# Convolution front end, latent attention with rotary keys, and routed LoRA layer

A Trainium2 kernel in raw Bass, and a series of changes to it. Each change is traced through the code, then its result is given.

The kernel works in stages: `weights_stage` and `token_phase` turn 16 batches into latents and a residual kept on chip, `attention_phase` adds 32 rounds of attention to the residual, and `ffn_phase` adds a routed low-rank layer and stores the result. Operands are split into fp16 high and low parts: the scalar engine writes the high part, the vector engine writes the low part, and the tensor engine multiplies the pairs into PSUM. Each engine runs its own program, and counting semaphores such as `ht_done`, `ht_hi` and `ht_lo` order them. `pipeline` unrolls the first and last batches in Python and loops over the middle ones, while guards of the form `ok(lag)` decide whether a step has a batch, `i - lag`, to serve. In `attention_phase` every loop trip of `rounds` builds `Round` objects that hold the register values of the previous, current and next round.

## The inputs

The reference program's inputs, by name, type and shape:

~~~text
x: float32 [16, 64, 2048]
L0_tok_conv_in_w: float32 [128, 64, 7]
L0_tok_dw_w: float32 [128, 1, 5]
L0_tok_dw_b: float32 [128]
L0_tok_pw_w: float32 [128, 128, 1]
L0_tok_gn1_w: float32 [128]
L0_tok_gn1_b: float32 [128]
L0_tok_gn2_w: float32 [128]
L0_tok_gn2_b: float32 [128]
L0_attn_w_qa: float32 [1024, 384]
L0_attn_g_qa: float32 [384]
L0_attn_w_qb: float32 [384, 6144]
L0_attn_w_kva: float32 [1024, 192]
L0_attn_g_kva: float32 [128]
L0_attn_w_kvb: float32 [128, 8192]
L0_attn_w_o: float32 [4096, 1024]
L0_ffn_W_base: float32 [1024, 1024]
L0_ffn_b_base: float32 [1024]
L0_ffn_W_router: float32 [8, 1024]
L0_ffn_A: float32 [8, 16, 1024]
L0_ffn_B: float32 [8, 1024, 16]
~~~

## The kernel

This version passes the check below. Parts that the changes do not touch are left out, as marked.

~~~python
from contextlib import ExitStack
import concourse.bass as bass
from concourse import mybir
F32 = mybir.dt.float32
F16 = mybir.dt.float16
I32 = mybir.dt.int32
ALU = mybir.AluOpType
ACT = mybir.ActivationFunctionType
AX = mybir.AxisListType
B, CI, T, CH = 16, 64, 2048, 128
TAPS, PAD, DW_TAPS, DW_PAD = 7, 3, 5, 2
PAIRS = (TAPS + 1) // 2
D = T // 2
P = 128
KT = D // P
QR, KVR, RD, NH = 384, 128, 64, 32
QT = QR // P
QK = RD + 128
TOK = B * CH
CHUNK = 512
HEADS = 4
GROUPS = NH // HEADS
QUAD = 4
ROUNDS = GROUPS * (B // QUAD)
RAW_Q, RAW_K, RAW_V, RAW_O, RAW_R = 0, QR, QR + P, QR + 2 * P, QR + 2 * P + D
RAW = RAW_R + QT * RD
NE, RANK = 8, 16
HA = NE * RANK + NE
GN_EPS, LN_EPS, RMS_EPS = 1e-5, 1e-5, 1e-6
LORA_SCALE = 2.0
RSQRT_MAGIC = float(0x5F3759DF)
SENTINEL = -3.0e38
X_S, CW_S = 2.0**4, 2.0**8
DW_S, PW_S = 2.0**6, 2.0**8
LN_S, AW_S = 2.0**8, 2.0**8
QC_S, KC_S = 2.0**6, 2.0**6
KR_S, QRO_S = 2.0**7, 2.0**7
WP_S, WR_S, M_S = 2.0**9, 2.0**8, 2.0**10
QP_S = QC_S * WP_S / 2.0**7
PR_S = 2.0**12
O_S = 2.0**8
HW_S, LB_S = 2.0**8, 2.0**8
assert QP_S * KC_S == KR_S * QRO_S
assert HW_S * LB_S == LN_S * AW_S
def pipeline(eng, body, first, lags, steady, unroll=2):
    assert steady >= max(lags)
    lo, hi = steady, B + min(lags)
    hi -= (hi - lo) % unroll
    for i in range(first, lo):
        body(i, i % 2, lambda lag, i=i: 0 <= i - lag < B)
    with eng.Fori(lo, hi - unroll + 1, unroll) as r:
        for u in range(unroll):
            body(r + u if u else r, (lo + u) % 2, lambda lag: True)
    for i in range(hi, B + max(lags)):
        body(i, i % 2, lambda lag, i=i: 0 <= i - lag < B)
def newton_rsqrt(pool, link, y, v, t):
    link(pool.tensor_scalar(y.bitcast(I32), v.bitcast(I32), -0.5, RSQRT_MAGIC, ALU.mult, ALU.add))
    for _ in range(3):
        link(pool.tensor_tensor(t, y, y, ALU.mult))
        link(pool.tensor_tensor(t, t, v, ALU.mult))
        link(pool.tensor_scalar(t, t, -0.5, 1.5, ALU.mult, ALU.add))
        link(pool.tensor_tensor(y, y, t, ALU.mult))
RSQRT_LINKS = 13
def wait_apart(eng, passed, *waits):
    for sem, value in waits:
        eng.wait_ge(sem, value)
    eng.sem_inc(passed, 1)
class Chain:
    def __init__(self, eng, sem, batch, per, passed=None):
        self.eng, self.sem, self.base, self.per, self.n = eng, sem, batch * per, per, 0
        self.passed = passed
    def __call__(self, ins):
        self.n += 1
        assert self.n <= self.per
        ins.then_inc(self.sem, 1)
        if self.n < self.per:
            if self.passed:
                wait_apart(self.eng, self.passed, (self.sem, self.base + self.n))
            else:
                self.eng.wait_ge(self.sem, self.base + self.n)
def weights_stage(nc, keep, wc_d, wqk_d, pw_d, rows_d, params_d, consts_d):
    with ExitStack() as ctx:
        raw_c = ctx.enter_context(nc.sbuf_tensor("raw_c", [P, PAIRS * CH], F32))
        raw_qk = ctx.enter_context(nc.sbuf_tensor("raw_qk", [P, KT * (QR + KVR + RD)], F32))
        raw_pw = ctx.enter_context(nc.sbuf_tensor("raw_pw", [P, CH], F32))
        loaded = [ctx.enter_context(nc.semaphore(f"w_loaded{i}")) for i in range(6)]
        high = ctx.enter_context(nc.semaphore("w_high"))
        low = ctx.enter_context(nc.semaphore("w_low"))
        ident_done = ctx.enter_context(nc.semaphore("ident_done"))
        fills = ctx.enter_context(nc.semaphore("fills"))
        block = ctx.enter_context(nc.Block())
        splits = [
            (raw_c[:, :], keep["wc_h"][:, :], keep["wc_l"][:, :], CW_S),
            (raw_pw[:, :], keep["pw_h"][:, :], keep["pw_l"][:, :], PW_S),
            (raw_qk[:, :], keep["wqk_h"][:, :], keep["wqk_l"][:, :], AW_S),
        ]
        @block.sync
        def _(sp):
            sp.dma_start(raw_c[:, :], wc_d).then_inc(loaded[0], 16)
            sp.dma_start(raw_pw[:, :], pw_d).then_inc(loaded[1], 16)
            sp.dma_start(raw_qk[:, :], wqk_d).then_inc(loaded[2], 16)
            sp.dma_start(keep["consts"][:, :], consts_d).then_inc(loaded[3], 16)
            sp.dma_start(keep["params"][:, :], params_d).then_inc(loaded[4], 16)
            sp.dma_start(keep["gains"][:, :], rows_d.partition_broadcast(P)).then_inc(loaded[5], 16)
            sp.wait_ge(loaded[4], 16)
            sp.wait_ge(loaded[5], 16)
        @block.scalar
        def _(act):
            for n, (raw, h, _, s) in enumerate(splits):
                act.wait_ge(loaded[n], 16)
                act.activation(h, raw, ACT.Copy, scale=s).then_inc(high, 1)
            act.wait_ge(loaded[3], 16)
            act.activation(keep["ident_h"][:, :], keep["consts"][:, 0:P], ACT.Copy).then_inc(ident_done, 1)
        @block.vector
        def _(dve):
            dve.memset(keep["mean_mat"][:, :], 1.0 / P).then_inc(fills, 1)
            for n, (raw, h, l, s) in enumerate(splits):
                dve.wait_ge(high, n + 1)
                dve.scalar_tensor_tensor(out=l, in0=raw, scalar=s, in1=h, op0=ALU.mult,
                                         op1=ALU.subtract).then_inc(low, 1)
            dve.wait_ge(low, len(splits))
def token_phase(nc, keep, x_d):
    XW = T + 2 * PAD
    with ExitStack() as ctx:
        def sb(name, shape, dt=F32):
            return ctx.enter_context(nc.sbuf_tensor(name, shape, dt))
        def pb(name):
            return ctx.enter_context(nc.psum_tensor(name, [P, CHUNK], F32))
        def sem(name):
            return ctx.enter_context(nc.semaphore(name))
# ... lines 131 to 161 left out
        COEF = RSQRT_LINKS + 6
        COEF3 = RSQRT_LINKS + 3
        NRM = RSQRT_LINKS + 5
# ... lines 165 to 174 left out
        def _(sp):
            def load(b):
                sp.dma_start(x_f[0:CI, PAD:PAD + T], x_d[bass.ds(b, 1), :, :].rearrange("a c t -> (a c) t")
                             ).then_inc(x_loaded, 16)
                sp.dma_start(x_f[CI:P, PAD - 1:PAD - 1 + T],
                             x_d[bass.ds(b, 1), :, :].rearrange("a c t -> (a c) t")).then_inc(x_loaded, 16)
            sp.wait_ge(zeroed_x, 1)
            load(0)
            with sp.Fori(1, B) as b:
                sp.wait_ge(x_hi, b)
                sp.wait_ge(x_lo, b)
                load(b)
        @block.scalar
        def _(act):
            def body(i, p, ok):
                def copy_y1(c):
                    act.wait_ge(conv_done, i * 4 + c + 1)
                    act.activation(y1[p][:, c * CHUNK:(c + 1) * CHUNK], conv_ps[c % 2][:, :], ACT.Copy
                                   ).then_inc(y1_copied, 1)
                if ok(0):
                    copy_y1(0)
                if ok(-1):
                    act.wait_ge(x_loaded, i * 32 + 64)
                    if not isinstance(i, int) or i >= 1:
                        act.wait_ge(conv_done, i * 4)
                    act.activation(x_h[1 - p][:, :], x_f[:, :], ACT.Copy, scale=X_S).then_inc(x_hi, 1)
                if ok(4):
                    b = i - 4
                    act.wait_ge(tail1_done, b + 1)
                    act.activation(keep["qct_h"][:, :, bass.ds(b * P, P)],
                                   turn_ps[:, 0:QR].rearrange("p (k n) -> p k n", k=QT),
                                   ACT.Copy, scale=QC_S).then_inc(t1_hi, 1)
                    act.activation(keep["kct_h"][:, bass.ds(b * P, P)], turn_ps[:, QR:QR + P],
                                   ACT.Copy, scale=KC_S).then_inc(t1_hi, 1)
                    act.activation(keep["kc_h"][:, bass.ds(b * P, P)], k_n[:, :], ACT.Copy, scale=KC_S
                                   ).then_inc(kc_hi, 1)
                if ok(0):
                    copy_y1(1)
                if ok(4):
                    b = i - 4
                    act.wait_ge(tail2_done, b + 1)
                    act.activation(keep["kr_h"][:, bass.ds(b * P, P)], turn_ps[:, 0:P], ACT.Copy,
                                   scale=KR_S / (LN_S * AW_S)).then_inc(t2_hi, 1)
                if ok(1):
                    b = i - 1
# ... lines 220 to 222 left out
                    act.activation(g1[:, DW_PAD:DW_PAD + T], y1[1 - p][:, :], ACT.Gelu, bias=c1[:, 1:2],
                                   scale=c1[:, 0:1]).then_inc(gelu1_done, 1)
                if ok(0):
                    copy_y1(2)
                def hidden_high(hf):
                    b = i - 3
                    act.wait_ge(ht_done, b * 2 + hf + 1)
                    if hf == 0 and (not isinstance(i, int) or b >= 1):
                        act.wait_ge(proj_done, b)
                    act.activation(ht_h[:, hf * CHUNK:(hf + 1) * CHUNK], turn_ps[:, :], ACT.Copy,
                                   scale=LN_S).then_inc(ht_hi, 1)
                if ok(3):
                    hidden_high(0)
                if ok(2):
                    b = i - 2
                    act.wait_ge(coef2, b * COEF + COEF)
                    for hf in range(2):
                        act.activation(resid[:, bass.ds(b * D + hf * CHUNK, CHUNK)], pw_ps[hf][:, :],
                                       ACT.Gelu, bias=c2[:, 1:2], scale=c2[:, 0:1]).then_inc(gelu2_done, 1)
                if ok(0):
                    copy_y1(3)
                if ok(1):
                    b = i - 1
                    act.wait_ge(dw_step, b * DW_TAPS + DW_TAPS)
                    if not isinstance(i, int) or b >= 1:
                        act.wait_ge(pw_done, b * 2)
                    act.activation(dw_h[:, :], dw[:, :], ACT.Copy, scale=DW_S).then_inc(dw_hi, 1)
                if ok(2):
                    b = i - 2
                    act.wait_ge(coef3, b * COEF3 + COEF3)
                    if not isinstance(i, int) or b >= 1:
                        act.wait_ge(ht_done, b * 2)
                    act.activation(hid[:, :], resid[:, bass.ds(b * D, D)], ACT.Identity, bias=c3[:, 1:2],
                                   scale=c3[:, 0:1]).then_inc(hid_done, 1)
                if ok(3):
                    hidden_high(1)
# ... lines 259 to 273 left out
            def groupnorm(b, sem_c, out, s, v, s_in, eps, gain):
                wait_apart(pool, pool_passed, (s_in, b + 1))
                link = Chain(pool, sem_c, b, COEF, pool_passed)
                mean, sq, y, t = s[:, 0:1], s[:, 1:2], v[:, 2:3], v[:, 3:4]
                var = v[:, 0:1]
                link(pool.tensor_tensor(var, mean, mean, ALU.mult))
                link(pool.tensor_tensor(var, sq, var, ALU.subtract))
                link(pool.tensor_scalar(var, var, 0.0, eps, ALU.max, ALU.add))
                newton_rsqrt(pool, link, y, var, t)
                link(pool.tensor_tensor(out[:, 0:1], y, params[:, gain:gain + 1], ALU.mult))
                link(pool.tensor_tensor(t, mean, out[:, 0:1], ALU.mult))
                link(pool.tensor_tensor(out[:, 1:2], params[:, gain + 1:gain + 2], t, ALU.subtract))
# ... lines 286 to 320 left out
        def _(dve):
            dve.memset(x_f[:, :], 0.0).then_inc(zeroed_x, 1)
            def body(i, p, ok):
# ... lines 324 to 335 left out
                def stats1(c):
                    dve.wait_ge(y1_copied, i * 4 + c + 1)
                    dve.bn_stats(bn1[:, c, :], y1[p][:, c * CHUNK:(c + 1) * CHUNK]).then_inc(bn1_done, 1)
                def low(out, src, scale, high, done):
                    dve.scalar_tensor_tensor(out=out, in0=src, scalar=scale, in1=high, op0=ALU.mult,
                                             op1=ALU.subtract).then_inc(done, 1)
# ... lines 342 to 371 left out
                def hidden_low(hf):
                    b = i - 3
                    dve.wait_ge(ht_hi, b * 2 + hf + 1)
                    sl = slice(hf * CHUNK, (hf + 1) * CHUNK)
                    low(ht_l[:, sl], turn_ps[:, :], LN_S, ht_h[:, sl], ht_lo)
# ... lines 377 to 422 left out
                if ok(3):
# ... lines 424 to 437 left out
                    HR = RD // 2
# ... lines 439 to 452 left out
        def _(pe):
            def body(i, p, ok):
                later = not isinstance(i, int)
                def conv(c):
# ... lines 457 to 461 left out
                    for w, x in ((wc_h, x_h), (wc_l, x_h), (wc_h, x_l)):
                        for m in range(PAIRS):
# ... lines 464 to 466 left out
                            n += 1
                    last.then_inc(conv_done, 1)
                def turn_hidden(hf):
                    b = i - 3
                    if hf == 0:
                        pe.wait_ge(hid_done, b + 1)
                        if later or b >= 1:
                            pe.wait_ge(t2_lo, b)
                            pe.wait_ge(ht_lo, b * 2)
                    else:
                        pe.wait_ge(ht_lo, b * 2 + 1)
                    for k in range(4):
                        last = pe.transpose(turn_ps[:, k * P:(k + 1) * P],
                                            hid[:, (4 * hf + k) * P:(4 * hf + k + 1) * P], ident)
                    last.then_inc(ht_done, 1)
                if ok(0):
                    conv(0)
# ... lines 484 to 490 left out
                if ok(4):
                    b = i - 4
                    pe.wait_ge(qn_done, b + 1)
                    pe.wait_ge(kn_done, b + 1)
                    pe.wait_ge(ht_lo, b * 2 + 2)
                    for k in range(QT):
                        pe.transpose(turn_ps[:, k * P:(k + 1) * P], q_n[:, k * P:(k + 1) * P], ident)
                    pe.transpose(turn_ps[:, QR:QR + P], k_n[:, :], ident).then_inc(tail1_done, 1)
                if ok(0):
                    conv(1)
                if ok(4):
                    b = i - 4
                    pe.wait_ge(kr_step, b * 5 + 5)
                    pe.wait_ge(t1_lo, b * 2 + 2)
                    pe.transpose(turn_ps[:, 0:P], kr2[:, :], ident).then_inc(tail2_done, 1)
                if ok(2):
                    b = i - 2
# ... lines 508 to 531 left out
                if ok(3):
# ... lines 533 to 538 left out
                    for k in range(KT):
                        if k % 4 == 0:
                            pe.wait_ge(ht_lo, b * 2 + k // 4 + 1)
                        for n, (h, w) in enumerate(((ht_h, wqk_h), (ht_h, wqk_l), (ht_l, wqk_h))):
                            lhs = h[:, k * P:(k + 1) * P]
                            first, end = k == 0 and n == 0, k == KT - 1 and n == 2
                            pe.matmul(q_ps[:, 0:QR], lhs, w[:, k, 0:QR], start=first, stop=end)
                            last = pe.matmul(kv_ps[:, 0:KVR + RD], lhs, w[:, k, QR:QR + KVR + RD],
                                             start=first, stop=end)
                    last.then_inc(proj_done, 1)
            pipeline(pe, body, 0, [0, 1, 2, 3, 4], 4)
def fresh(eng, value, most):
    if isinstance(value, int):
        return value
    register = eng.alloc_register(None)
    eng.reg_mov(register, value)
    return eng.snap(register, min_val=0, max_val=most)
class Round:
    def __init__(self, eng, t):
        nq = B // QUAD
        self.t = t
        self.known = isinstance(t, int)
        self.slot = fresh(eng, t * QUAD, ROUNDS * QUAD)
        self.group = fresh(eng, t // nq, GROUPS)
        self.side = fresh(eng, (t // nq) % 2, 1)
        self.tok = fresh(eng, (t % nq) * (QUAD * P), (nq - 1) * QUAD * P)
        self.half = fresh(eng, (t % 2) * (HEADS * CHUNK), HEADS * CHUNK)
        self.place = fresh(eng, t % HEADS, HEADS - 1)
def attention_phase(nc, keep, heads_d):
    with ExitStack() as ctx:
        def sb(name, shape, dt=F32):
            return ctx.enter_context(nc.sbuf_tensor(name, shape, dt))
        def pb(name, dt=F32):
            return ctx.enter_context(nc.psum_tensor(name, [P, CHUNK], dt))
        def sem(name):
            return ctx.enter_context(nc.semaphore(name))
        raw = sb("raw", [P, RAW])
# ... lines 576 to 598 left out
        EXP_SCALE = QK ** -0.5 / (QP_S * KC_S)
        block = ctx.enter_context(nc.Block())
        def rounds(eng, start, body):
            def run(t, more):
                body(Round(eng, t - 1) if not isinstance(t, int) or t else None, Round(eng, t),
                     Round(eng, t + 1) if not isinstance(t, int) or t < ROUNDS - 1 else None, more)
            start()
            run(0, True)
            with eng.Fori(1, ROUNDS - HEADS) as t:
                run(t, True)
            with eng.Fori(ROUNDS - HEADS, ROUNDS - 1) as t:
                run(t, False)
            run(ROUNDS - 1, False)
        @block.sync
        def _(sp):
            def load(h):
                sp.dma_start(raw[:, :], heads_d[bass.ds(h, 1), :, :].rearrange("a p n -> (a p) n")
                             ).then_inc(raw_loaded, 16)
            load(0)
            with sp.Fori(1, NH) as h:
                sp.wait_ge(prod_done, h * 3)
                sp.wait_ge(wr_lo, h)
                load(h)
        @block.scalar
        def _(act):
            def high(out, src, scale, done):
                act.activation(out, src, ACT.Copy, scale=scale).then_inc(done, 1)
            def prod_high(h, sd, k, part, fresh):
                act.wait_ge(prod_done, h * 3 + part + 1)
                if part == 0:
# ... lines 629 to 639 left out
            def query_high(r, j):
                act.wait_ge(qp_done, r.slot + (j + 1))
                if not r.known or r.t >= 2:
                    act.wait_ge(s_done, r.slot - 4)
                high(qp_h[:, bass.ds(r.half + j * CHUNK, CHUNK)], qp_ps[:, :],
                     QP_S / (QC_S * WP_S), qp_hi)
            def rope_high(s):
                act.wait_ge(rot_step, s * 4 + 4)
                if not isinstance(s, int) or s >= 1:
                    act.wait_ge(zt_done, s)
                high(z[:, :, 0:RD], rz[:, :, :], QRO_S / (QC_S * WR_S), z_hi)
            def rope_copy(s):
                act.wait_ge(zt_done, s + 1)
                if not isinstance(s, int) or s >= 1:
                    act.wait_ge(s_done, s)
                act.activation(zt[:, :, :].rearrange("p h n -> p (h n)"), zt_ps[:, :], ACT.Copy
                               ).then_inc(zt_copied, 1)
            def start():
                for h in range(HEADS):
                    for part in range(3):
                        prod_high(h, 0, h, part, True)
                rope_high(0)
                rope_copy(0)
                for j in range(HEADS):
                    query_high(Round(act, 0), j)
# ... lines 665 to 692 left out
        def _(dve):
            def low(out, src, scale, high, done):
                dve.scalar_tensor_tensor(out=out, in0=src, scalar=scale, in1=high, op0=ALU.mult,
                                         op1=ALU.subtract).then_inc(done, 1)
# ... lines 697 to 711 left out
            def query_low(r, j):
                dve.wait_ge(qp_hi, r.slot + (j + 1))
                at = bass.ds(r.half + j * CHUNK, CHUNK)
                low(qp_l[:, at], qp_ps[:, :], QP_S / (QC_S * WP_S), qp_h[:, at], qp_lo)
            HR = RD // 2
# ... lines 717 to 731 left out
            def rope_low(s):
                dve.wait_ge(z_hi, s + 1)
                low(z[:, :, RD:2 * RD], rz[:, :, :], QRO_S / (QC_S * WR_S), z[:, :, 0:RD], z_lo)
            def add_out(r, j, hf):
                dve.wait_ge(out_done, r.slot * 2 + (j * 2 + hf + 1))
                at = bass.ds(r.tok * (D // P) + (j * D + hf * CHUNK), CHUNK)
                dve.scalar_tensor_tensor(out=resid[:, at], in0=out_ps[hf][:, :], scalar=1.0 / (O_S * M_S),
                                         in1=resid[:, at], op0=ALU.mult, op1=ALU.add).then_inc(out_added, 1)
            def start():
                for h in range(HEADS):
                    for part in range(3):
                        prod_low(h, 0, h, part)
                rotate(0)
                rope_low(0)
                for j in range(HEADS):
                    query_low(Round(dve, 0), j)
            def body(before, now, after, more):
                for j in range(QUAD):
# ... lines 750 to 754 left out
                    if before or j:
                        dve.wait_ge(exp_done, s * 4)
                    dve.tensor_scalar(nmx[:, :], mx[:, :], -EXP_SCALE, None, ALU.mult).then_inc(max_step, 1)
                    if after or j < QUAD - 1:
                        rotate(s + 1)
# ... lines 760 to 781 left out
                if not after:
                    for hf in range(2):
                        add_out(now, QUAD - 1, hf)
                    dve.wait_ge(out_added, ROUNDS * 8)
            rounds(dve, start, body)
        @block.tensor
        def _(pe):
            def products(h, part):
# ... lines 790 to 796 left out
                else:
                    at = RAW_O + (part - 1) * CHUNK
                    last = pe.matmul(prod_ps[:, :], raw[:, RAW_V:RAW_V + P], raw[:, at:at + CHUNK],
                                     start=True, stop=True)
                last.then_inc(prod_done, 1)
            def queries(r, j):
                pe.wait_ge(prod_lo, r.group * (3 * HEADS) + (3 * j + 1))
                if not r.known or r.t or j:
                    pe.wait_ge(qp_lo, r.slot + j)
                side, tok = fresh(pe, r.side, 1), fresh(pe, r.tok, TOK - QUAD * P)
                n = 0
                for w, q in ((wp_h, qct_h), (wp_l, qct_h), (wp_h, qct_l)):
                    for k in range(QT):
                        last = pe.matmul(qp_ps[:, :],
                                         w[:, bass.ds(side, 1), k, j, :].rearrange("p a n -> p (a n)"),
                                         q[:, k, bass.ds(tok, CHUNK)], start=n == 0, stop=n == 3 * QT - 1)
                        n += 1
                last.then_inc(qp_done, 1)
            def rope(r, j):
                pe.wait_ge(wr_lo, r.group * HEADS + HEADS)
                if not r.known or r.t or j:
                    pe.wait_ge(rot_step, r.slot * 4 + (4 * j - 1))
                side, tok = fresh(pe, r.side, 1), fresh(pe, r.tok, TOK - QUAD * P)
                n = 0
                for q, w in ((qct_h, wr_h), (qct_h, wr_l), (qct_l, wr_h)):
                    for k in range(QT):
                        last = pe.matmul(rope_ps[:, 0:HEADS * RD], q[:, k, bass.ds(tok + j * P, P)],
                                         w[:, bass.ds(side, 1), k, :].rearrange("p a n -> p (a n)"),
                                         start=n == 0, stop=n == 3 * QT - 1)
                        n += 1
                last.then_inc(rope_done, 1)
            def turn_rope(s):
                pe.wait_ge(z_lo, s + 1)
                if not isinstance(s, int) or s >= 1:
                    pe.wait_ge(zt_copied, s)
                for h in range(HEADS):
                    last = pe.transpose(zt_ps[:, h * P:(h + 1) * P], z[:, h, :], ident_h[:, :])
                last.then_inc(zt_done, 1)
            def scores(r, j):
                pe.wait_ge(qp_lo, r.slot + 4)
                pe.wait_ge(zt_copied, r.slot + (j + 1))
                if not r.known or r.t or j:
                    pe.wait_ge(exp_done, r.slot * 4 + 4 * j)
                keys = bass.ds(fresh(pe, r.tok, TOK - QUAD * P) + j * P, P)
                half = fresh(pe, r.half, HEADS * CHUNK)
                for h in range(HEADS):
                    out = s_ps[:, h * P:(h + 1) * P]
                    q = bass.ds(half + (j * P + h * CHUNK), P)
                    pe.matmul(out, qp_h[:, q], kct_h[:, keys], start=True, stop=False)
                    pe.matmul(out, qp_h[:, q], kct_l[:, keys], start=False, stop=False)
                    pe.matmul(out, qp_l[:, q], kct_h[:, keys], start=False, stop=False)
                    pe.matmul(out, zt[:, h, :], kr_h[:, keys], start=False, stop=False)
                    last = pe.matmul(out, zt[:, h, :], kr_l[:, keys], start=False, stop=True)
                last.then_inc(s_done, 1)
            def outputs(r, j):
                pe.wait_ge(o_lo, r.slot + (j + 1))
                pe.wait_ge(prod_lo, r.group * (3 * HEADS) + 3 * HEADS)
                side = fresh(pe, r.side, 1)
                for hf in range(2):
                    if not r.known or r.t or j:
                        pe.wait_ge(out_added, r.slot * 2 + (j * 2 + hf - 1))
                    for h in range(HEADS):
                        at = bass.ds(side * (HEADS * D) + (h * D + hf * CHUNK), CHUNK)
                        pe.matmul(out_ps[hf][:, :], ot_h[:, h, :], m_h[:, at], start=h == 0, stop=False)
                        pe.matmul(out_ps[hf][:, :], ot_h[:, h, :], m_l[:, at], start=False, stop=False)
                        last = pe.matmul(out_ps[hf][:, :], ot_l[:, h, :], m_h[:, at], start=False,
                                         stop=h == HEADS - 1)
                    last.then_inc(out_done, 1)
            def start():
                for h in range(HEADS):
                    for part in range(3):
                        products(h, part)
                rope(Round(pe, 0), 0)
                turn_rope(0)
                for j in range(HEADS):
                    queries(Round(pe, 0), j)
            def body(before, now, after, more):
                for j in range(QUAD):
# ... lines 875 to 899 left out
                    pe.matmul(pt_ps[:, :], kc_l[:, at], pt_h[:, :], start=False, stop=False)
                    pe.matmul(pt_ps[:, :], kc_h[:, at], pt_l[:, :], start=False, stop=True).then_inc(av_done, 1)
                    if more and j < 3:
                        products(now.t + HEADS, j)
# ... lines 904 to 906 left out
def ffn_phase(nc, keep, wb_d, ha_d, lb_d, bias_d, out_d):
    with ExitStack() as ctx:
        def sb(name, shape, dt=F32):
            return ctx.enter_context(nc.sbuf_tensor(name, shape, dt))
        def pb(name):
            return ctx.enter_context(nc.psum_tensor(name, [P, CHUNK], F32))
        def sem(name):
            return ctx.enter_context(nc.semaphore(name))
# ... lines 915 to 944 left out
        COEF = RSQRT_LINKS + 3
        ROUTE = 12
        resid, ident = keep["resid"], keep["consts"][:, 0:P]
        UN = 1.0 / (LN_S * AW_S)
        block = ctx.enter_context(nc.Block())
        @block.sync
        def _(sp):
            sp.dma_start(raw_ha[:, :], ha_d).then_inc(small_loaded[0], 16)
            sp.dma_start(raw_lb[:, :], lb_d).then_inc(small_loaded[1], 16)
            sp.dma_start(bias[:, :], bias_d.partition_broadcast(P)).then_inc(small_loaded[2], 16)
            for k in range(KT):
                if k >= 2:
                    sp.wait_ge(split_lo, k - 1)
                sp.dma_start(stage[k % 2][:, :], wb_d[:, k, :]).then_inc(stage_loaded[k % 2], 16)
            def store(b, p):
                sp.wait_ge(result_done, b * 2 + 2)
                sp.dma_start(out_d[bass.ds(b, 1), :, :].rearrange("a p n -> (a p) n"), result[p][:, :]
                             ).then_inc(stored[p], 16)
# ... lines 963 to 968 left out
        def _(act):
# ... lines 970 to 972 left out
            act.wait_ge(small_loaded[1], 16)
            act.activation(lb_h[:, :], raw_lb[:, :], ACT.Copy, scale=LB_S).then_inc(small_hi, 1)
            for k in range(KT):
                act.wait_ge(stage_loaded[k % 2], 16 * (k // 2 + 1))
                act.activation(wb_h[:, k, :], stage[k % 2][:, :], ACT.Copy, scale=AW_S).then_inc(split_hi, 1)
            def body(i, p, ok):
                if ok(0):
                    act.wait_ge(route_step, i * ROUTE + 3)
                    act.activation(ex[:, :], logits[:, 0:NE], ACT.Exp, bias=nbest[:, 0:1], scale=UN
                                   ).then_inc(ex_done, 1)
                if ok(-1):
                    act.wait_ge(coef, i * COEF + 2 * COEF)
                    if not isinstance(i, int) or i >= 0:
                        act.wait_ge(ht_done, i * 2 + 2)
                    act.activation(hid[:, :], resid[:, bass.ds((i + 1) * D, D)], ACT.Identity,
                                   bias=cf[:, 1:2], scale=cf[:, 0:1]).then_inc(hid_done, 1)
                if ok(0):
                    act.wait_ge(hwt_done, i + 1)
                    if not isinstance(i, int) or i >= 1:
                        act.wait_ge(out_done, i * 2)
                    act.activation(hwt_h[:, :], hwt_ps[:, 0:P], ACT.Copy, scale=HW_S * UN).then_inc(hwt_hi, 1)
                if ok(-1):
                    for hf in range(2):
                        act.wait_ge(ht_done, i * 2 + hf + 3)
                        act.activation(ht_h[1 - p][:, hf * CHUNK:(hf + 1) * CHUNK], turn_ps[hf][:, :],
                                       ACT.Copy, scale=LN_S).then_inc(ht_hi, 1)
            pipeline(act, body, -1, [-1, 0], 2)
        @block.gpsimd
        def _(pool):
            def body(i, p, ok):
                if ok(0):
                    wait_apart(pool, pool_passed, (ln_step, i * 3 + 3))
                    link = Chain(pool, coef, i, COEF, pool_passed)
                    link(pool.tensor_scalar(v[:, 0:1], st[:, 1:2], LN_EPS, None, ALU.add))
                    newton_rsqrt(pool, link, cf[:, 0:1], v[:, 0:1], v[:, 1:2])
                    link(pool.tensor_scalar(v[:, 2:3], st[:, 0:1], -1.0, None, ALU.mult))
                    link(pool.tensor_tensor(cf[:, 1:2], v[:, 2:3], cf[:, 0:1], ALU.mult))
                    pool.wait_ge(hid_done, i + 1)
                    at = bass.ds(i * D, D)
                    pool.tensor_tensor(resid[:, at], resid[:, at], bias[:, :], ALU.add).then_inc(biased, 1)
            pool.wait_ge(small_loaded[2], 16)
            pipeline(pool, body, 0, [0], 2)
        @block.vector
        def _(dve):
            def low(out, src, scale, high, done):
                dve.scalar_tensor_tensor(out=out, in0=src, scalar=scale, in1=high, op0=ALU.mult,
                                         op1=ALU.subtract).then_inc(done, 1)
            dve.memset(logits[:, NE:], SENTINEL).then_inc(filled, 1)
            dve.memset(taken[:, :], SENTINEL).then_inc(filled, 1)
            def body(i, p, ok):
                later = not isinstance(i, int)
                if ok(-2):
                    if later or i >= -1:
                        dve.wait_ge(coef, (i + 2) * COEF)
                    for hf in range(2):
                        dve.bn_stats(bn[:, hf, :], resid[:, bass.ds((i + 2) * D + hf * CHUNK, CHUNK)]
                                     ).then_inc(ln_step, 1)
                    wait_apart(dve, dve_passed, (ln_step, (i + 2) * 3 + 2))
                    dve.bn_aggr(st[:, :], bn[:, :, :]).then_inc(ln_step, 1)
                if not later and i == -2:
                    low(ha_l[:, :, :].rearrange("p k n -> p (k n)"), raw_ha[:, :], AW_S,
                        ha_h[:, :, :].rearrange("p k n -> p (k n)"), small_lo)
                    low(lb_l[:, :], raw_lb[:, :], LB_S, lb_h[:, :], small_lo)
                    for k in range(KT):
                        dve.wait_ge(split_hi, k + 1)
                        low(wb_l[:, k, :], stage[k % 2][:, :], AW_S, wb_h[:, k, :], split_lo)
                if ok(0):
                    dve.wait_ge(ha_done, i + 1)
                    if later or i >= 1:
                        dve.wait_ge(ex_done, i)
                    link = Chain(dve, route_step, i, ROUTE, dve_passed)
                    link(dve.tensor_copy(logits[:, 0:NE], ha_ps[:, NE * RANK:HA]))
# ... lines 1045 to 1048 left out
                    link(dve.tensor_tensor(mask[:, :], left[:, 0:NE], logits[:, 0:NE], ALU.not_equal))
                    dve.wait_ge(ex_done, i + 1)
                    link(dve.tensor_tensor(wsel[:, :], ex[:, :], mask[:, :], ALU.mult))
                    link(dve.tensor_reduce(wsum[:, :], wsel[:, :], AX.X, ALU.add))
                    link(dve.reciprocal(wrec[:, :], wsum[:, :]))
                    link(dve.tensor_scalar(comb[:, :], wsel[:, :], wrec[:, 0:1], LORA_SCALE, ALU.mult, ALU.mult))
                    if later or i >= 1:
                        dve.wait_ge(hwt_done, i)
                    link(dve.tensor_tensor(hw[:, :, :],
                                           ha_ps[:, 0:NE * RANK].rearrange("p (e r) -> p e r", e=NE),
                                           comb[:, :, None].broadcast_to([P, NE, RANK]), ALU.mult))
                    dve.wait_ge(hwt_hi, i + 1)
                    link(dve.scalar_tensor_tensor(out=hwt_l[:, :], in0=hwt_ps[:, 0:P], scalar=HW_S * UN,
                                                  in1=hwt_h[:, :], op0=ALU.mult, op1=ALU.subtract))
                if ok(-1):
                    for hf in range(2):
                        dve.wait_ge(ht_hi, i * 2 + hf + 3)
                        sl = slice(hf * CHUNK, (hf + 1) * CHUNK)
                        low(ht_l[1 - p][:, sl], turn_ps[hf][:, :], LN_S, ht_h[1 - p][:, sl], ht_lo)
                if ok(0):
                    if later or i >= 2:
                        dve.wait_ge(stored[p], later_store(i, p))
                    dve.wait_ge(biased, i + 1)
                    for hf in range(2):
                        dve.wait_ge(out_done, i * 2 + hf + 1)
                        dve.scalar_tensor_tensor(out=result[p][:, hf * CHUNK:(hf + 1) * CHUNK],
                                                 in0=out_ps[p][hf][:, :], scalar=UN,
                                                 in1=resid[:, bass.ds(i * D + hf * CHUNK, CHUNK)],
                                                 op0=ALU.mult, op1=ALU.add).then_inc(result_done, 1)
            def later_store(i, p):
                return (i - p) * 8
# ... lines 1080 to 1083 left out
        def _(pe):
            def body(i, p, ok):
                later = not isinstance(i, int)
                if ok(0):
                    pe.wait_ge(ht_lo, i * 2 + 2)
                    if later or i >= 1:
                        pe.wait_ge(route_step, i * ROUTE - 1)
                    n = 0
                    for k in range(KT):
                        for h, w in ((ht_h, ha_h), (ht_h, ha_l), (ht_l, ha_h)):
                            last = pe.matmul(ha_ps[:, 0:HA], h[p][:, k * P:(k + 1) * P], w[:, k, :],
                                             start=n == 0, stop=n == 3 * KT - 1)
                            n += 1
                    last.then_inc(ha_done, 1)
                    if later or i >= 2:
                        pe.wait_ge(result_done, i * 2 - 2)
                    def base(hf):
                        for k in range(KT):
                            if not later and i == 0 and hf == 0:
                                pe.wait_ge(split_lo, k + 1)
                            for n, (h, w) in enumerate(((ht_h, wb_h), (ht_h, wb_l), (ht_l, wb_h))):
                                pe.matmul(out_ps[p][hf][:, :], h[p][:, k * P:(k + 1) * P],
                                          w[:, k, hf * CHUNK:(hf + 1) * CHUNK],
                                          start=k == 0 and n == 0, stop=False)
                    base(0)
                    pe.wait_ge(route_step, i * ROUTE + 11)
                    pe.transpose(hwt_ps[:, 0:P], hw[:, :, :].rearrange("p e r -> p (e r)"), ident
                                 ).then_inc(hwt_done, 1)
                    base(1)
                if ok(-1):
                    pe.wait_ge(hid_done, i + 2)
                    for hf in range(2):
                        if later or i >= 0:
                            pe.wait_ge(ht_lo, i * 2 + hf + 1)
                        for k in range(4):
                            last = pe.transpose(turn_ps[hf][:, k * P:(k + 1) * P],
                                                hid[:, (4 * hf + k) * P:(4 * hf + k + 1) * P], ident)
                        last.then_inc(ht_done, 1)
                if ok(0):
                    pe.wait_ge(route_step, i * ROUTE + 12)
                    for hf in range(2):
                        sl = slice(hf * CHUNK, (hf + 1) * CHUNK)
# ... lines 1126 to 1131 left out
def build(nc, x_d, wc_d, pw_d, wqk_d, rows_d, params_d, consts_d, heads_d, wb_d, ha_d, lb_d, bias_d, out_d):
    nc.disable_value_cache = True
    with ExitStack() as whole:
        def make(ctx, shapes):
            return {n: ctx.enter_context(nc.sbuf_tensor(n, list(s), dt)) for n, s, dt in shapes}
        keep = make(whole, [("resid", (P, B * D), F32), ("consts", (P, P + 2 * RD), F32),
                            ("ident_h", (P, P), F16), ("mean_mat", (P, P), F32)])
        with ExitStack() as first_two:
            latents = [("qct", (P, QT, TOK)), ("kct", (P, TOK)), ("kc", (P, TOK)), ("kr", (P, TOK))]
            keep.update(make(first_two, [(f"{n}_{part}", s, F16) for n, s in latents for part in "hl"]))
            with ExitStack() as first:
                keep.update(make(first, [
                    ("params", (P, 10), F32), ("gains", (P, QR + KVR), F32),
                    ("wc_h", (P, PAIRS * CH), F16), ("wc_l", (P, PAIRS * CH), F16),
                    ("pw_h", (P, CH), F16), ("pw_l", (P, CH), F16),
                    ("wqk_h", (P, KT * (QR + KVR + RD)), F16), ("wqk_l", (P, KT * (QR + KVR + RD)), F16)]))
                weights_stage(nc, keep, wc_d, wqk_d, pw_d, rows_d, params_d, consts_d)
                token_phase(nc, keep, x_d)
            nc.disable_value_cache = False
            attention_phase(nc, keep, heads_d)
            nc.disable_value_cache = True
        ffn_phase(nc, keep, wb_d, ha_d, lb_d, bias_d, out_d)
def rotary_tables(np):
    inv_freq = 1.0 / np.float32(10000.0) ** (np.arange(0, RD, 2, dtype=np.float32) / np.float32(RD))
    angles = np.outer(np.arange(CH, dtype=np.float32), inv_freq).astype(np.float32)
    c, s = np.cos(angles), np.sin(angles)
    return np.concatenate([c, c, -s, s], axis=1).astype(np.float32)
def kernel(**inputs):
    import numpy as np
    import concourse.bacc as bacc
# ... lines 1162 to 1187 left out
    args = [nc.dram_tensor(n, v.shape, mybir.dt.from_np(v.dtype), kind="ExternalInput").ap()
            for n, v in arrays.items()]
    args.append(nc.dram_tensor("tower_out", (B, CH, D), F32, kind="ExternalOutput").ap())
# ... lines 1191 to 1194 left out
~~~

## The check

Each version is built for the chip and then run in the instruction-level simulator with its race detector on. The run must end, and the outputs must be finite and agree with the reference within bounds. A version can fail by a data race (a PSUM bank conflict among them), a semaphore race, a deadlock, NaN or inf, wrong values, a read of memory that it has not written, or a refusal by the build. The simulator fills memory that was never written with NaN and refuses most reads of bytes that still belong to an earlier tile.

## Change 1, to the kernel above

~~~diff
--- before.py
+++ after.py
@@ -1060,12 +1060,6 @@
                     dve.wait_ge(hwt_hi, i + 1)
                     link(dve.scalar_tensor_tensor(out=hwt_l[:, :], in0=hwt_ps[:, 0:P], scalar=HW_S * UN,
                                                   in1=hwt_h[:, :], op0=ALU.mult, op1=ALU.subtract))
-                if ok(-1):
-                    for hf in range(2):
-                        dve.wait_ge(ht_hi, i * 2 + hf + 3)
-                        sl = slice(hf * CHUNK, (hf + 1) * CHUNK)
-                        low(ht_l[1 - p][:, sl], turn_ps[hf][:, :], LN_S, ht_h[1 - p][:, sl], ht_lo)
-                if ok(0):
                     if later or i >= 2:
                         dve.wait_ge(stored[p], later_store(i, p))
                     dve.wait_ge(biased, i + 1)
@@ -1147,9 +1141,7 @@
                     ("wqk_h", (P, KT * (QR + KVR + RD)), F16), ("wqk_l", (P, KT * (QR + KVR + RD)), F16)]))
                 weights_stage(nc, keep, wc_d, wqk_d, pw_d, rows_d, params_d, consts_d)
                 token_phase(nc, keep, x_d)
-            nc.disable_value_cache = False
             attention_phase(nc, keep, heads_d)
-            nc.disable_value_cache = True
         ffn_phase(nc, keep, wb_d, ha_d, lb_d, bias_d, out_d)
 def rotary_tables(np):
     inv_freq = 1.0 / np.float32(10000.0) ** (np.arange(0, RD, 2, dtype=np.float32) / np.float32(RD))
~~~

The change removes the `ht_l` split from the vector body of `ffn_phase`, joining the two `ok(0)` parts, and leaves `nc.disable_value_cache` at True through `attention_phase`. Two things are to be checked: whether `ht_l` is written and `ht_lo` reaches the counts that the tensor engine awaits, and whether `attention_phase` gets current register values, within each engine's registers, with the cache disabled.

The removed loop passed `ht_lo` to `low` as `done`: it wrote `ht_l` and raised `ht_lo` once per half, twice per batch. Without it the count stays 0, while the tensor engine still opens batch 0 with `pe.wait_ge(ht_lo, i * 2 + 2)`, a wait for 2. The `ha_ps` matmuls stand behind that wait, so `ha_done` stays 0 and the vector engine stops at `dve.wait_ge(ha_done, i + 1)`, ahead of its first `route_step` link.

The scalar engine has issued `hid` for batch 0 and opens `i` = 0 with a wait for `route_step` at 3, so `hid_done` stays 1. Gpsimd at `i` = 1 waits for `hid_done` at 2. All four engines are now parked. The unwritten `ht_l` is a second fault, but the matmuls that read it lie behind the same `ht_lo` wait.

In `attention_phase`, `fresh` still moves each field into its own register and snaps it inside the trip. With the cache disabled, values computed from the fields are not kept for reuse, and no wait count changes. The stop is in `ffn_phase`, which follows.

Verdict: it deadlocks.

Result: the version deadlocked.

~~~text
DeadlockException: Deadlock detected!
simulate(): machine quiescent with 43 timeline(s) still parked — deadlock:
  core 0 I-13981: parked on SemWait { wait: SyncWait { sync_type: semaphore, id: 194, ant_name: Some("route_step"), wait_mode: sem_ge_imm, wait_value: Some(3), wait_reg: None }, receive_overhead_ns: 8 }
  core 0 I-13983: parked on DeviceAcquire { device: Engine { engine: Activation, component: WAIT_STAGE }, role: OTHER, parts: DeviceParts { mask: 65535, mode: 0 } }
  core 0 I-14229: parked on SemWait { wait: SyncWait { sync_type: semaphore, id: 188, ant_name: Some("fhid_done"), wait_mode: sem_ge_imm, wait_value: Some(2), wait_reg: None }, receive_overhead_ns: 35 }
  core 0 I-14231: parked on DeviceAcquire { device: Engine { engine: Pool, component: WAIT_STAGE }, role: OTHER, parts: DeviceParts { mask: 65535, mode: 0 } }
[cut]
~~~

## Change 2, to the kernel above

~~~diff
--- before.py
+++ after.py
@@ -547,23 +547,19 @@
                                              start=first, stop=end)
                     last.then_inc(proj_done, 1)
             pipeline(pe, body, 0, [0, 1, 2, 3, 4], 4)
-def fresh(eng, value, most):
-    if isinstance(value, int):
-        return value
-    register = eng.alloc_register(None)
-    eng.reg_mov(register, value)
-    return eng.snap(register, min_val=0, max_val=most)
 class Round:
     def __init__(self, eng, t):
+        def held(v):
+            return v if isinstance(v, int) else eng.snap(v)
         nq = B // QUAD
         self.t = t
         self.known = isinstance(t, int)
-        self.slot = fresh(eng, t * QUAD, ROUNDS * QUAD)
-        self.group = fresh(eng, t // nq, GROUPS)
-        self.side = fresh(eng, (t // nq) % 2, 1)
-        self.tok = fresh(eng, (t % nq) * (QUAD * P), (nq - 1) * QUAD * P)
-        self.half = fresh(eng, (t % 2) * (HEADS * CHUNK), HEADS * CHUNK)
-        self.place = fresh(eng, t % HEADS, HEADS - 1)
+        self.slot = held(t * QUAD)
+        self.group = held(t // nq)
+        self.side = held((t // nq) % 2)
+        self.tok = held((t % nq) * (QUAD * P))
+        self.half = held((t % 2) * (HEADS * CHUNK))
+        self.place = held(t % HEADS)
 def attention_phase(nc, keep, heads_d):
     with ExitStack() as ctx:
         def sb(name, shape, dt=F32):
@@ -803,25 +799,23 @@
                 pe.wait_ge(prod_lo, r.group * (3 * HEADS) + (3 * j + 1))
                 if not r.known or r.t or j:
                     pe.wait_ge(qp_lo, r.slot + j)
-                side, tok = fresh(pe, r.side, 1), fresh(pe, r.tok, TOK - QUAD * P)
                 n = 0
                 for w, q in ((wp_h, qct_h), (wp_l, qct_h), (wp_h, qct_l)):
                     for k in range(QT):
                         last = pe.matmul(qp_ps[:, :],
-                                         w[:, bass.ds(side, 1), k, j, :].rearrange("p a n -> p (a n)"),
-                                         q[:, k, bass.ds(tok, CHUNK)], start=n == 0, stop=n == 3 * QT - 1)
+                                         w[:, bass.ds(r.side, 1), k, j, :].rearrange("p a n -> p (a n)"),
+                                         q[:, k, bass.ds(r.tok, CHUNK)], start=n == 0, stop=n == 3 * QT - 1)
                         n += 1
                 last.then_inc(qp_done, 1)
             def rope(r, j):
                 pe.wait_ge(wr_lo, r.group * HEADS + HEADS)
                 if not r.known or r.t or j:
                     pe.wait_ge(rot_step, r.slot * 4 + (4 * j - 1))
-                side, tok = fresh(pe, r.side, 1), fresh(pe, r.tok, TOK - QUAD * P)
                 n = 0
                 for q, w in ((qct_h, wr_h), (qct_h, wr_l), (qct_l, wr_h)):
                     for k in range(QT):
-                        last = pe.matmul(rope_ps[:, 0:HEADS * RD], q[:, k, bass.ds(tok + j * P, P)],
-                                         w[:, bass.ds(side, 1), k, :].rearrange("p a n -> p (a n)"),
+                        last = pe.matmul(rope_ps[:, 0:HEADS * RD], q[:, k, bass.ds(r.tok + j * P, P)],
+                                         w[:, bass.ds(r.side, 1), k, :].rearrange("p a n -> p (a n)"),
                                          start=n == 0, stop=n == 3 * QT - 1)
                         n += 1
                 last.then_inc(rope_done, 1)
@@ -837,11 +831,10 @@
                 pe.wait_ge(zt_copied, r.slot + (j + 1))
                 if not r.known or r.t or j:
                     pe.wait_ge(exp_done, r.slot * 4 + 4 * j)
-                keys = bass.ds(fresh(pe, r.tok, TOK - QUAD * P) + j * P, P)
-                half = fresh(pe, r.half, HEADS * CHUNK)
+                keys = bass.ds(r.tok + j * P, P)
                 for h in range(HEADS):
                     out = s_ps[:, h * P:(h + 1) * P]
-                    q = bass.ds(half + (j * P + h * CHUNK), P)
+                    q = bass.ds(r.half + (j * P + h * CHUNK), P)
                     pe.matmul(out, qp_h[:, q], kct_h[:, keys], start=True, stop=False)
                     pe.matmul(out, qp_h[:, q], kct_l[:, keys], start=False, stop=False)
                     pe.matmul(out, qp_l[:, q], kct_h[:, keys], start=False, stop=False)
@@ -851,12 +844,11 @@
             def outputs(r, j):
                 pe.wait_ge(o_lo, r.slot + (j + 1))
                 pe.wait_ge(prod_lo, r.group * (3 * HEADS) + 3 * HEADS)
-                side = fresh(pe, r.side, 1)
                 for hf in range(2):
                     if not r.known or r.t or j:
                         pe.wait_ge(out_added, r.slot * 2 + (j * 2 + hf - 1))
                     for h in range(HEADS):
-                        at = bass.ds(side * (HEADS * D) + (h * D + hf * CHUNK), CHUNK)
+                        at = bass.ds(r.side * (HEADS * D) + (h * D + hf * CHUNK), CHUNK)
                         pe.matmul(out_ps[hf][:, :], ot_h[:, h, :], m_h[:, at], start=h == 0, stop=False)
                         pe.matmul(out_ps[hf][:, :], ot_h[:, h, :], m_l[:, at], start=False, stop=False)
                         last = pe.matmul(out_ps[hf][:, :], ot_l[:, h, :], m_h[:, at], start=False,
@@ -1029,7 +1021,12 @@
                                      ).then_inc(ln_step, 1)
                     wait_apart(dve, dve_passed, (ln_step, (i + 2) * 3 + 2))
                     dve.bn_aggr(st[:, :], bn[:, :, :]).then_inc(ln_step, 1)
-                if not later and i == -2:
+                if ok(-1):
+                    for hf in range(2):
+                        dve.wait_ge(ht_hi, i * 2 + hf + 3)
+                        sl = slice(hf * CHUNK, (hf + 1) * CHUNK)
+                        low(ht_l[1 - p][:, sl], turn_ps[hf][:, :], LN_S, ht_h[1 - p][:, sl], ht_lo)
+                if not later and i == -1:
                     low(ha_l[:, :, :].rearrange("p k n -> p (k n)"), raw_ha[:, :], AW_S,
                         ha_h[:, :, :].rearrange("p k n -> p (k n)"), small_lo)
                     low(lb_l[:, :], raw_lb[:, :], LB_S, lb_h[:, :], small_lo)
@@ -1147,9 +1144,7 @@
                     ("wqk_h", (P, KT * (QR + KVR + RD)), F16), ("wqk_l", (P, KT * (QR + KVR + RD)), F16)]))
                 weights_stage(nc, keep, wc_d, wqk_d, pw_d, rows_d, params_d, consts_d)
                 token_phase(nc, keep, x_d)
-            nc.disable_value_cache = False
             attention_phase(nc, keep, heads_d)
-            nc.disable_value_cache = True
         ffn_phase(nc, keep, wb_d, ha_d, lb_d, bias_d, out_d)
 def rotary_tables(np):
     inv_freq = 1.0 / np.float32(10000.0) ** (np.arange(0, RD, 2, dtype=np.float32) / np.float32(RD))
~~~

The change replaces `fresh` with plain `snap` values, keeps the value cache disabled in `attention_phase`, adds an `ht_l` split in `ffn_phase`, and runs the weight splits at `i == -1` after it. Two things are to be checked: whether the vector engine's first `ht_hi` wait can be met before `split_lo` advances, and whether the `Round` values stay current and fit the registers.

At `i` = -1 the vector body now meets `dve.wait_ge(ht_hi, i * 2 + hf + 3)`, a wait for 1, ahead of the block under `if not later and i == -1:`, whose last loop raises `split_lo`. `ht_hi` is raised in the scalar body, and `pipeline(act, body, -1, [-1, 0], 2)` follows the scalar loop over the `KT` = 8 slices of `wb_h`.

Sync fills the two `stage` buffers for k = 0 and 1 without a wait. For k = 2 it runs `sp.wait_ge(split_lo, k - 1)`, a wait for 1. The scalar loop handles two slices, then waits for `stage_loaded[0]` at 32, which needs that third load. So the load needs `split_lo`, `split_lo` needs the vector engine past `ht_hi`, and `ht_hi` needs the scalar engine past the load. Gpsimd waits for `hid_done` at 1. The older `ok(-1)` split also remains, doubling `ht_lo` to 4 per batch, but it lies behind the parked wait.

The `Round` fields are snapped from `t` inside each trip, so they stay current. One snap replaces a moved register and its snap, and nothing is cached.

Verdict: it deadlocks.

Result: the version deadlocked.

~~~text
DeadlockException: Deadlock detected!
simulate(): machine quiescent with 28 timeline(s) still parked — deadlock:
  core 0 I-16866: parked on SemWait { wait: SyncWait { sync_type: semaphore, id: 203, ant_name: Some("split_lo"), wait_mode: sem_ge_imm, wait_value: Some(1), wait_reg: None }, receive_overhead_ns: 0 }
  core 0 I-16921: parked on SemWait { wait: SyncWait { sync_type: semaphore, id: 206, ant_name: Some("stage_loaded0"), wait_mode: sem_ge_imm, wait_value: Some(32), wait_reg: None }, receive_overhead_ns: 8 }
  core 0 I-16923: parked on DeviceAcquire { device: Engine { engine: Activation, component: WAIT_STAGE }, role: OTHER, parts: DeviceParts { mask: 65535, mode: 0 } }
  core 0 I-16925: parked on DeviceAcquire { device: Engine { engine: Activation, component: WAIT_STAGE }, role: OTHER, parts: DeviceParts { mask: 65535, mode: 0 } }
[cut]
~~~

## Change 3, to the kernel above

~~~diff
--- before.py
+++ after.py
@@ -851,12 +851,11 @@
             def outputs(r, j):
                 pe.wait_ge(o_lo, r.slot + (j + 1))
                 pe.wait_ge(prod_lo, r.group * (3 * HEADS) + 3 * HEADS)
-                side = fresh(pe, r.side, 1)
                 for hf in range(2):
                     if not r.known or r.t or j:
                         pe.wait_ge(out_added, r.slot * 2 + (j * 2 + hf - 1))
                     for h in range(HEADS):
-                        at = bass.ds(side * (HEADS * D) + (h * D + hf * CHUNK), CHUNK)
+                        at = bass.ds(r.side * (HEADS * D) + (h * D + hf * CHUNK), CHUNK)
                         pe.matmul(out_ps[hf][:, :], ot_h[:, h, :], m_h[:, at], start=h == 0, stop=False)
                         pe.matmul(out_ps[hf][:, :], ot_h[:, h, :], m_l[:, at], start=False, stop=False)
                         last = pe.matmul(out_ps[hf][:, :], ot_l[:, h, :], m_h[:, at], start=False,
@@ -1147,9 +1146,7 @@
                     ("wqk_h", (P, KT * (QR + KVR + RD)), F16), ("wqk_l", (P, KT * (QR + KVR + RD)), F16)]))
                 weights_stage(nc, keep, wc_d, wqk_d, pw_d, rows_d, params_d, consts_d)
                 token_phase(nc, keep, x_d)
-            nc.disable_value_cache = False
             attention_phase(nc, keep, heads_d)
-            nc.disable_value_cache = True
         ffn_phase(nc, keep, wb_d, ha_d, lb_d, bias_d, out_d)
 def rotary_tables(np):
     inv_freq = 1.0 / np.float32(10000.0) ** (np.arange(0, RD, 2, dtype=np.float32) / np.float32(RD))
~~~

In `outputs`, the `m_h` and `m_l` offsets now come from `r.side` without a local copy, and the value cache stays disabled through `attention_phase`. Two things are to be checked: whether every engine's registers suffice for the values that `attention_phase` computes with the cache disabled, and whether the offset made from `r.side` selects the right half of `m_h` and `m_l` in each round.

`Round` still builds its six fields with `fresh`, and a trip of `rounds` still makes three of them. `outputs` gives up one register, the copy `side`, and `r.side`, the source of that copy, serves in its place. The cache setting decides whether a computed value is kept for a later use. Disabled, a wait value such as `r.slot * 2 + (j * 2 + hf - 1)` or a slice start lasts for its own use, so no more values are live together than under the setting with which the kernel above fits. The loops of `token_phase` and `ffn_phase` are already built with the flag at True.

`side` is `(t // nq) % 2` with `nq` = 4: rounds 0 to 3 give 0, rounds 4 to 7 give 1, and so on. The field carries the same upper bound, 1, that the copy carried. The start `r.side * (HEADS * D) + (h * D + hf * CHUNK)` runs from 0 to 3584 for side 0 and from 4096 to 7680 for side 1, 512 columns each. The wait `r.group * (3 * HEADS) + 3 * HEADS` reads the same `r`, so the group awaited and the half addressed belong to one round.

Verdict: it passes the check.

Result: the version passed the check.
